# A change to a kernel

A Trainium2 kernel in raw Bass. Each change is traced through the code before it is run; then its result is given, and at the end why.

## The inputs

From the reference program:

~~~python
kernel_name = 'mk_cond_seq_d1_seqx_r2_a1fec1'
~~~

The reference program's inputs, by name, type and shape:

~~~text
x: float32 [32, 128, 512]
cond_1024: float32 [32, 512]
mask_BxSxSx11_ik0: int32 [32, 128, 128, 11]
L0_cond_W_self: float32 [512, 1024]
L0_cond_b_self: float32 [512]
L0_cond_w_bias: float32 [11]
L0_cond_b_bias: float32 []
L0_cond_Wq: float32 [2, 512, 512]
L0_cond_bq: float32 [2, 512]
L0_cond_Wk: float32 [2, 512, 512]
L0_cond_bk: float32 [2, 512]
L0_cond_Wout: float32 [2, 16, 32, 512]
L0_cond_bout: float32 [2, 512]
~~~

## The kernel

This version passes the check below. Parts that the changes do not touch are left out, as marked.

~~~python
from contextlib import ExitStack
import numpy as np
import concourse.bass as bass
from concourse import mybir
F32 = mybir.dt.float32
F32R = mybir.dt.float32r
I32 = mybir.dt.int32
ALU = mybir.AluOpType
ACT = mybir.ActivationFunctionType
AX_X = mybir.AxisListType.X
P = 128
NEG = -9000000000000000.0
def cond_gat_kernel(nc, xkT, xrT, xT, condT, member, adj, WvT, WqqT, b_self, w_bias, b_bias, WqT, bq, WkT, bk,
                    WoT, bout, v_dram, out):
    B, _, FC, N = xT.shape
    F = FC * P
    G, _, _, GB, R = xrT.shape
    L = w_bias.shape[1]
    M = N - R
    MP, DH, D = 32, 32, 2
    HP = F // (2 * DH)
    NB = N // 32
    TOK, REST, KT = GB * N, GB * R, B * M
    KH = KT // 2
    BH = B // 2
    KB = KT // P
    SCALE = float(1.0 / np.sqrt(DH))
    assert HP == 2 * FC and KT % P == 0 and 4 * MP == P and KH <= 512
    with ExitStack() as ctx:
        def sb(name, shape, dt=F32, where=ctx):
            return where.enter_context(nc.sbuf_tensor(name, shape, dt))
        def sem(name):
            return ctx.enter_context(nc.semaphore(name))
        wv_hi, wv_lo = sb("wv_hi", [P, FC, F], F32R), sb("wv_lo", [P, FC, F], F32R)
        kT = sb("kT", [P, HP, KT])
        sf_kv = sb("sf_kv", [P, FC, KT])
        cvec = sb("cvec", [P, F], F32R)
        onehot = sb("onehot", [P, KT], F32R)
        ones = sb("ones", [P, P])
        ind = sb("ind", [P, B])
        cond_sb = sb("cond_sb", [P, FC, P])
        bself_c, bq_c, bk_c = sb("bself_c", [P, FC]), sb("bq_c", [P, HP]), sb("bk_c", [P, HP])
# ... lines 43 to 49 left out
        comb_c = [sb(f"comb_c{k}", [P, NB * M]) for k in range(2)]
        comb = [sb(f"comb{k}", [P, GB, NB * M]) for k in range(2)]
# ... lines 52 to 61 left out
        with ExitStack() as first:
            kv_hi, kv_lo = sb("kv_hi", [P, FC, KT], F32R, first), sb("kv_lo", [P, FC, KT], F32R, first)
        qT = sb("qT", [P, HP, TOK])
        x_res = sb("x_res", [P, 2, FC, N])
        with ExitStack() as first:
            wk_hi, wk_lo = sb("wk_hi", [P, FC, 2 * F], F32R, first), sb("wk_lo", [P, FC, 2 * F], F32R, first)
        k_bd = sb("k_bd", [P, HP, GB, P])
        v_bd = sb("v_bd", [P, GB, HP, 2 * DH])
        with ExitStack() as first:
            v_out = [sb(f"v_out{k}", [P, 2 * F], F32, first)[:, 0:F] for k in range(2)]
        wT = [sb(f"wT{k}", [P, HP, N]) for k in range(2)]
        SLOTS = 10
        with ExitStack() as first:
            stage = [sb(f"stage{k}", [P, F], F32, first) for k in range(SLOTS)]
        s = [sb(f"s{k}", [P, HP * NB, 32]) for k in range(3)]
        w = [sb(f"w{k}", [P, HP * NB, 32]) for k in range(2)]
        psum = ctx.enter_context(nc.psum_tensor("psum", [P, 8, 512], F32))
        bank = [psum[:, k, :] for k in range(8)]
        aff = [psum[:, 3:5, :], psum[:, 5:7, :]]
        out_ps = bank[7]
        stage_full = [sem(f"stage_full{k}") for k in range(SLOTS)]
        xk_full = [sem(f"xk_full{c}") for c in range(FC + 1)]
        cond_full, small_full, bout_full = sem("cond_full"), sem("small_full"), sem("bout_full")
        raw_full = [sem(f"raw_full{k}") for k in range(2)]
        adj_full, comb_full = sem("adj_full"), [sem(f"comb_full{k}") for k in range(2)]
        v_out_free = [sem(f"v_out_free{k}") for k in range(2)]
        v_full = sem("v_full")
        xres_full = [sem(f"xres_full{k}") for k in range(2)]
        stored = [sem(f"stored{k}") for k in range(2)]
        ones_ready, onehot_zeroed = sem("ones_ready"), sem("onehot_zeroed")
        k_zeroed, v_zeroed, w_zeroed, w_preset = sem("k_zeroed"), sem("v_zeroed"), sem("w_zeroed"), sem("w_preset")
        w_rounded, w_split = sem("w_rounded"), sem("w_split")
        xk_rounded, xk_split = sem("xk_rounded"), sem("xk_split")
        xk_paired, xk_summed, kv_sums_done, kv_onehot = sem("xk_paired"), sem("xk_summed"), sem("kv_sums_done"), sem("kv_onehot")
        cond_done, cond_rounded, cond_split = sem("cond_done"), sem("cond_rounded"), sem("cond_split")
        bk_scaled = sem("bk_scaled")
        kv_mm, kv_kept, kv_rounded, kv_split = sem("kv_mm"), sem("kv_kept"), sem("kv_rounded"), sem("kv_split")
        key_mm, key_kept = sem("key_mm"), sem("key_kept")
        val_mm, val_kept = sem("val_mm"), sem("val_kept")
        x_rounded, x_split, x_paired, x_summed = sem("x_rounded"), sem("x_split"), sem("x_paired"), sem("x_summed")
        sums_done, onehot_done = sem("sums_done"), sem("onehot_done")
        sf_mm, sf_kept, sf_rounded, sf_split, kv_filled = sem("sf_mm"), sem("sf_kept"), sem("sf_rounded"), sem("sf_split"), sem("kv_filled")
        q_mm, q_kept = sem("q_mm"), sem("q_kept")
        kbd_done = sem("kbd_done")
        adj_step, comb_done = sem("adj_step"), sem("comb_done")
        aff_done, s_done, s_added, s_maxed, s_shifted, s_exped = (sem("aff_done"), sem("s_done"), sem("s_added"),
                                                                  sem("s_maxed"), sem("s_shifted"), sem("s_exped"))
        s_summed, s_inverted, w_done, wt_done = sem("s_summed"), sem("s_inverted"), sem("w_done"), sem("wt_done")
        pv_done, sf_added, result_done = sem("pv_done"), sem("sf_added"), sem("result_done")
        SMALLS = 6
        NKV, NKEY, NVAL = 2 * FC, 2 * HP, D * KB
        WV, WQQ, WK, WO, WQ = 0, 4, 8, 16, 24
        LOADS = 32
        def split_index(load):
            return load if load < WQQ else load - FC
        def key_unit(i):
            pair, k = divmod(i, 4)
            return 2 * pair + k % 2, k // 2
        def early_bank(u):
            return u % 6
        def early_freed(u):
            if u < NKV:
                return kv_rounded, u + 1
            if u < NKV + NKEY:
                return key_kept, u - NKV + 1
            return val_kept, u - NKV - NKEY + 1
        MAIN = [("sum", 0, 0)]
# ... lines 129 to 131 left out
        def main_bank(u):
            return bank[MAIN.index(u) % 3]
        def main_freed(u):
            kind, g, o = u
            if kind == "sum":
                return onehot_done, g + 1
            if kind == "self":
                return sf_rounded, g * FC + o + 1
            return q_kept, g * HP + o + 1
        block = ctx.enter_context(nc.Block())
        @block.sync
        def _(sp):
            def load_weight(i):
# ... lines 145 to 161 left out
                else:
                    half, c = divmod(i - WQ, FC)
                    src = WqT[c * P:(c + 1) * P, half * F:(half + 1) * F]
                sp.dma_start(stage[slot][:], src).then_inc(stage_full[slot], 16)
            def load_raw(g, h):
                if g > 0:
                    sp.wait_ge(x_split, (g - 1) * 2 + h + 1)
                    sp.wait_ge(x_paired, (g - 1) * 2 + h + 1)
                sp.dma_start(x_raw[:, h].rearrange("p c (b r) -> p c b r", b=2),
                             xrT[g, :, :, 2 * h:2 * h + 2, :]).then_inc(raw_full[h], 16)
            def load_adj(g, k):
                if g * 2 + k > 0:
                    sp.wait_ge(adj_step, (g * 2 + k - 1) * 5 + 3)
                sp.dma_start(adj_sb[:].rearrange("p a l -> p (a l)"), adj[g, k]).then_inc(adj_full, 16)
            def spread_comb(g, k):
                sp.wait_ge(comb_done, g * 2 + k + 1)
                if g > 1:
                    sp.wait_ge(s_added, (g - 1) * GB)
                for d in range(D):
                    for b2 in range(2):
                        for e in range(2):
                            dst, src = (2 * d + e) * MP, (2 * d + b2) * MP
                            sp.dma_start(comb[g % 2][dst:dst + MP, 2 * k + b2, :], comb_c[k][src:src + MP, :]
                                         ).then_inc(comb_full[g % 2], 16)
            def load_values(g):
                if g > 0:
                    sp.wait_ge(pv_done, g * GB)
                for d in range(D):
                    for e in range(2):
                        row = (2 * d + e) * MP
                        for b in range(GB):
                            at = (g * GB + b) * M
                            sp.dma_start(v_bd[row:row + M, b, :, e * DH:(e + 1) * DH],
                                         v_dram[at:at + M, d, :].rearrange("m (h f) -> m h f", h=HP)
                                         [:, :, e * DH:(e + 1) * DH]).then_inc(v_full, 16)
            def load_res(g, b):
                i = g * GB + b
                if i >= 2:
                    sp.wait_ge(stored[b % 2], i // 2 * 16)
                sp.dma_start(x_res[:, b % 2], xT[i]).then_inc(xres_full[b % 2], 16)
            def store(g, b):
                i = g * GB + b
                sp.wait_ge(result_done, i + 1)
                sp.dma_start(out[i], x_res[:, b % 2]).then_inc(stored[b % 2], 16)
            for c in range(FC):
                sp.dma_start(xk_raw[:, c, 0:KH], xkT[0, :, c, :]).then_inc(xk_full[c], 16)
                load_weight(WV + c)
            sp.dma_start(cond_sb[:], condT.rearrange("(c p) b -> p c b", p=P)).then_inc(cond_full, 16)
            for c in range(FC):
                load_weight(WQQ + c)
            sp.dma_start(xk_raw[:, :, KH:KT], xkT[1]).then_inc(xk_full[FC], 16)
            sp.dma_start(ind[:], member).then_inc(small_full, 16)
            sp.dma_start(bself_c[:], b_self).then_inc(small_full, 16)
# ... lines 215 to 229 left out
            spread_comb(0, 1)
            load_raw(1, 0)
            load_raw(1, 1)
            for i in range(NVAL):
                d, r = divmod(i, KB)
                sp.wait_ge(val_kept, i + 1)
                sp.dma_start(v_dram[r * P:(r + 1) * P, d, :], v_out[i % 2]).then_inc(v_out_free[i % 2], 16)
            load_res(0, 0)
            load_res(0, 1)
            sp.wait_ge(v_zeroed, 1)
            for d in range(D):
                for e in range(2):
                    row = (2 * d + e) * MP + M
                    sp.dma_start(v_bd[row:row + 1, :, :, e * DH:(e + 1) * DH].rearrange("o b h g -> o (b h) g"),
                                 bout[d, e:e + 1]).then_inc(bout_full, 16)
            for k in range(2):
                sp.wait_ge(v_out_free[k], 16 * (NVAL // 2))
            load_values(0)
            for g in range(G):
                if g > 0:
                    load_res(g, 0)
# ... lines 251 to 271 left out
        def _(pe):
            def three_pass(ps, a_hi, a_lo, b_hi, b_lo, ready=None, close=True):
                for c in range(FC):
                    if ready is not None:
                        ready(c)
                    nc.tensor.matmul(ps, a_hi(c), b_hi(c), start=(c == 0), stop=False)
                    nc.tensor.matmul(ps, a_hi(c), b_lo(c), start=False, stop=False)
                    mm = nc.tensor.matmul(ps, a_lo(c), b_hi(c), start=False, stop=(close and c == FC - 1))
                return mm
            def early(u):
                if u >= 6:
                    pe.wait_ge(*early_freed(u - 6))
                return bank[early_bank(u)]
            def kv_main(h, o, ready=None):
                cols, toks = slice(o * P, (o + 1) * P), slice(h * KH, (h + 1) * KH)
                three_pass(early(h * FC + o)[:, 0:KH], lambda c: wv_hi[:, c, cols], lambda c: wv_lo[:, c, cols],
                           lambda c: xk_hi[:, c, toks], lambda c: xk_lo[:, c, toks], ready, close=False)
            def kv_cond(h, o):
                if o == 0:
                    pe.wait_ge(cond_split, 1)
                    pe.wait_ge(kv_onehot, h + 1)
                nc.tensor.matmul(bank[early_bank(h * FC + o)][:, 0:KH], cvec[:, o * P:(o + 1) * P],
                                 onehot[:, h * KH:(h + 1) * KH], start=False, stop=True).then_inc(kv_mm, 1)
            def kv_sums(h):
                pe.wait_ge(xk_summed, h + 1)
                if h == 0:
                    pe.wait_ge(ones_ready, 1)
                else:
                    pe.wait_ge(kv_onehot, 1)
                nc.tensor.matmul(bank[6][:, 0:KH], ones[:], x_pair[:, 0:KH], start=True, stop=True
                                 ).then_inc(kv_sums_done, 1)
            def split_of(load):
                return lambda c: pe.wait_ge(w_split, split_index(load) + c + 1)
            def first_ready(c):
                pe.wait_ge(xk_split, c + 1)
                pe.wait_ge(w_split, split_index(WV) + c + 1)
            kv_main(0, 0, first_ready)
            kv_main(0, 1)
            kv_main(0, 2)
            kv_sums(0)
            pe.wait_ge(cond_full, 16)
            for c in range(FC):
                pe.wait_ge(stage_full[WQQ + c], 16)
                mm = nc.tensor.matmul(bank[7], cond_sb[:, c, :], stage[WQQ + c][:], start=(c == 0), stop=(c == FC - 1))
            mm.then_inc(cond_done, 1)
# ... lines 317 to 343 left out
            def fresh(u):
                i = MAIN.index(u)
                if i >= 3:
                    pe.wait_ge(*main_freed(MAIN[i - 3]))
                else:
                    last = max(v for v in range(NKV + NKEY + NVAL) if early_bank(v) == i)
                    pe.wait_ge(*early_freed(last))
                return main_bank(u)
            def sums(g):
                ps = fresh(("sum", g, 0))
                pe.wait_ge(x_summed, (g + 1) * 2)
                nc.tensor.matmul(ps[:, 0:REST], ones[:], x_sum[:], start=True, stop=True).then_inc(sums_done, 1)
            def self_features(g, o):
                ps = fresh(("self", g, o))[:, 0:REST]
                cols = slice(o * P, (o + 1) * P)
                if o == 0:
                    pe.wait_ge(x_split, (g + 1) * 2)
                three_pass(ps, lambda c: wv_hi[:, c, cols], lambda c: wv_lo[:, c, cols],
                           lambda c: x_hi[:, c, :], lambda c: x_lo[:, c, :], close=False)
                if o == 0:
                    pe.wait_ge(onehot_done, g + 1)
                nc.tensor.matmul(ps, cvec[:, cols], onehot[:, 0:REST], start=False, stop=True).then_inc(sf_mm, 1)
            def queries(g, o):
                ps = fresh(("query", g, o))
                cols = slice(o * P, (o + 1) * P)
                if o == 0:
                    pe.wait_ge(sf_split, (g + 1) * FC)
                three_pass(ps, lambda c: wq_hi[:, c, cols], lambda c: wq_lo[:, c, cols],
                           lambda c: sf_hi[:, c].rearrange("p b n -> p (b n)"),
                           lambda c: sf_lo[:, c].rearrange("p b n -> p (b n)"),
                           split_of(WQ + o // FC * FC) if g == 0 and o % FC == 0 else None).then_inc(q_mm, 1)
            def scores(g, b):
                i = g * GB + b
                if b == 0:
                    pe.wait_ge(kbd_done, (g + 1) * 4)
                    pe.wait_ge(q_kept, (g + 1) * HP)
                if i >= 2:
                    pe.wait_ge(s_done, i - 1)
                else:
                    pe.wait_ge(val_kept, NVAL)
                for hp in range(HP):
                    mm = nc.tensor.matmul(aff[b % 2][:, hp // 4, hp % 4 * N:(hp % 4 + 1) * N], k_bd[:, hp, b, :],
                                          qT[:, hp, b * N:(b + 1) * N], start=True, stop=True)
                mm.then_inc(aff_done, 1)
            def attend(g, b):
                i = g * GB + b
                pe.wait_ge(wt_done, i + 1)
                if b == 0:
                    pe.wait_ge(v_full, (g + 1) * 16 * 4 * GB)
                    if g == 0:
                        pe.wait_ge(bout_full, 64)
                if i > 0:
                    pe.wait_ge(sf_added, i)
                for hp in range(HP):
                    rows = slice(hp % 2 * 2 * DH, (hp % 2 + 1) * 2 * DH)
                    mm = nc.tensor.matmul(out_ps[rows, hp // 2 * N:(hp // 2 + 1) * N], v_bd[:, b, hp, :],
                                          wT[i % 2][:, hp, :], start=True, stop=True)
                mm.then_inc(pv_done, 1)
            sums(0)
            for o in range(FC):
                self_features(0, o)
            for o in range(HP - 1):
                queries(0, o)
# ... lines 407 to 434 left out
        def _(act):
            def round_weight(i):
                act.wait_ge(stage_full[i % SLOTS], (i // SLOTS + 1) * 16)
                nc.scalar.activation(weight_hi(i), stage[i % SLOTS][:], ACT.Copy).then_inc(w_rounded, 1)
            def weight_hi(i):
                if i < WQQ:
                    return wv_hi[:, i, :]
                if i < WO:
                    half, c = divmod(i - WK, FC)
                    return wk_hi[:, c, half * F:(half + 1) * F]
                if i < WQ:
                    return wo_hi[(i - WO) // FC][:, (i - WO) % FC, :]
                half, c = divmod(i - WQ, FC)
                return wq_hi[:, c, half * F:(half + 1) * F]
            def kv_out(u):
                h, o = divmod(u, FC)
                toks = slice(h * KH, (h + 1) * KH)
                act.wait_ge(kv_mm, u + 1)
                ps = bank[early_bank(u)][:, 0:KH]
                nc.scalar.activation(sf_kv[:, o, toks], ps, ACT.Identity, bias=bself_c[:, o:o + 1]).then_inc(kv_kept, 1)
                nc.scalar.activation(kv_hi[:, o, toks], ps, ACT.Identity, bias=bself_c[:, o:o + 1]).then_inc(kv_rounded, 1)
            def key_out(i):
                hp, h = key_unit(i)
                act.wait_ge(key_mm, i + 1)
                nc.scalar.activation(kT[:, hp, h * KH:(h + 1) * KH], bank[early_bank(NKV + i)][:, 0:KH], ACT.Identity,
                                     bias=bk_c[:, hp:hp + 1], scale=SCALE).then_inc(key_kept, 1)
            def value_out(i):
                act.wait_ge(val_mm, i + 1)
                if i >= 2:
                    act.wait_ge(v_out_free[i % 2], i // 2 * 16)
                nc.scalar.activation(v_out[i % 2], bank[early_bank(NKV + NKEY + i)], ACT.Copy).then_inc(val_kept, 1)
            def round_x(g, h):
                act.wait_ge(raw_full[h], (g + 1) * 16)
                if g > 0:
                    act.wait_ge(sf_mm, g * FC)
                nc.scalar.activation(x_hi[:, :, h * 2 * R:(h + 1) * 2 * R], x_raw[:, h], ACT.Copy).then_inc(x_rounded, 1)
            def fill_kv(g):
                src = sf_kv[:, :, g * GB * M:(g + 1) * GB * M].rearrange("p c (b m) -> p c b m", b=GB)
                if g == 0:
                    act.wait_ge(val_mm, NVAL)
                else:
                    act.wait_ge(q_mm, g * HP)
                if g > 1:
                    act.wait_ge(result_done, (g - 1) * GB)
                nc.scalar.activation(sf[g % 2][:, :, :, 0:M], src, ACT.Copy).then_inc(kv_filled, 1)
                nc.scalar.activation(sf_hi[:, :, :, 0:M], src, ACT.Copy).then_inc(kv_filled, 1)
            def self_out(g, o):
                act.wait_ge(sf_mm, g * FC + o + 1)
                ps = main_bank(("self", g, o))[:, 0:REST].rearrange("p (b r) -> p b r", b=GB)
                nc.scalar.activation(sf[g % 2][:, o, :, M:N], ps, ACT.Identity, bias=bself_c[:, o:o + 1]).then_inc(sf_kept, 1)
                nc.scalar.activation(sf_hi[:, o, :, M:N], ps, ACT.Identity, bias=bself_c[:, o:o + 1]).then_inc(sf_rounded, 1)
            def query_out(g, o):
                act.wait_ge(q_mm, g * HP + o + 1)
                if o == 0 and g > 0:
                    act.wait_ge(aff_done, g * GB)
                nc.scalar.activation(qT[:, o, :], main_bank(("query", g, o)), ACT.Identity, bias=bq_c[:, o:o + 1]
                                     ).then_inc(q_kept, 1)
            def place_keys(g):
                if g == 0:
                    act.wait_ge(k_zeroed, 1)
                else:
                    act.wait_ge(aff_done, g * GB)
                for j in range(4):
                    rows = slice(j * MP, (j + 1) * MP)
                    nc.scalar.activation(k_bd[rows, :, :, j * MP:j * MP + M],
                                         kT[rows, :, g * GB * M:(g + 1) * GB * M].rearrange("p h (b m) -> p h b m", b=GB),
                                         ACT.Copy).then_inc(kbd_done, 1)
            def exponent(g, b):
                i = g * GB + b
                act.wait_ge(s_shifted, i + 1)
                nc.scalar.activation(s[i % 3][:, :, 0:M], s[i % 3][:, :, 0:M], ACT.Exp).then_inc(s_exped, 1)
            for c in range(FC):
                act.wait_ge(xk_full[c], 16)
                nc.scalar.activation(xk_hi[:, c, 0:KH], xk_raw[:, c, 0:KH], ACT.Copy).then_inc(xk_rounded, 1)
                round_weight(WV + c)
            act.wait_ge(xk_full[FC], 16)
            nc.scalar.activation(xk_hi[:, :, KH:KT], xk_raw[:, :, KH:KT], ACT.Copy).then_inc(xk_rounded, 1)
            round_weight(WK)
            round_weight(WK + 1)
            act.wait_ge(cond_done, 1)
            nc.scalar.activation(cvec[:], bank[7], ACT.Copy).then_inc(cond_rounded, 1)
            round_weight(WK + 2)
            round_weight(WK + 3)
# ... lines 518 to 521 left out
            for u in range(FC, NKV):
                kv_out(u)
                if u < NKV - 1:
                    round_weight(WK + 5 + u - FC)
            act.wait_ge(bk_scaled, 1)
            for i in range(NKEY):
                key_out(i)
                if i % 2 == 0:
                    round_weight(WO + i // 2)
            round_x(0, 0)
            round_x(0, 1)
            for i in range(NVAL):
                value_out(i)
                if i < 8:
                    round_weight(WQ + i)
            place_keys(0)
            fill_kv(0)
            for o in range(FC):
                self_out(0, o)
            query_out(0, 0)
            query_out(0, 1)
            round_x(1, 0)
# ... lines 544 to 548 left out
            for g in range(G):
# ... lines 550 to 556 left out
                self_out(n, 1)
                exponent(g, 0)
                self_out(n, 2)
                exponent(g, 1)
                self_out(n, 3)
                exponent(g, 2)
                place_keys(n)
                query_out(n, 0)
                query_out(n, 1)
                exponent(g, 3)
                query_out(n, 2)
                query_out(n, 3)
                if n + 1 < G:
# ... lines 570 to 577 left out
        def _(dve):
            def split_weight(i):
                j = split_index(i)
                dve.wait_ge(w_rounded, j + 1)
                if i < WQQ:
                    lo, hi = wv_lo[:, i, :], wv_hi[:, i, :]
                elif i < WO:
                    half, c = divmod(i - WK, FC)
                    lo, hi = wk_lo[:, c, half * F:(half + 1) * F], wk_hi[:, c, half * F:(half + 1) * F]
                elif i < WQ:
                    lo, hi = wo_lo[(i - WO) // FC][:, (i - WO) % FC, :], wo_hi[(i - WO) // FC][:, (i - WO) % FC, :]
                else:
                    half, c = divmod(i - WQ, FC)
                    lo, hi = wq_lo[:, c, half * F:(half + 1) * F], wq_hi[:, c, half * F:(half + 1) * F]
                nc.vector.tensor_tensor(lo, stage[i % SLOTS][:], hi.bitcast(F32), ALU.subtract).then_inc(w_split, 1)
            def kv_mark(h):
                dve.wait_ge(kv_sums_done, h + 1)
                if h == 0:
                    dve.wait_ge(small_full, 16 * SMALLS)
                nc.vector.scalar_tensor_tensor(
                    out=onehot[:, h * KH:(h + 1) * KH].rearrange("p (b m) -> p b m", m=M),
                    in0=bank[6][:, 0:KH].rearrange("p (b m) -> p b m", m=M), scalar=0.0,
                    in1=ind[:, h * BH:(h + 1) * BH].unsqueeze(2).broadcast_to([P, BH, M]),
                    op0=ALU.not_equal, op1=ALU.mult).then_inc(kv_onehot, 1)
            def kv_low(u):
                h, o = divmod(u, FC)
                toks = slice(h * KH, (h + 1) * KH)
                dve.wait_ge(kv_rounded, u + 1)
                dve.wait_ge(kv_kept, u + 1)
                nc.vector.tensor_tensor(kv_lo[:, o, toks], sf_kv[:, o, toks], kv_hi[:, o, toks].bitcast(F32),
                                        ALU.subtract).then_inc(kv_split, 1)
            def combine(g, k):
                i = g * 2 + k
                if i >= 2:
                    dve.wait_ge(comb_full[(g - 1) % 2], ((g - 1) // 2 * 16 + (k + 1) * 8) * 16)
                dve.wait_ge(adj_full, (i + 1) * 16)
                nc.vector.tensor_reduce(count[:], adj_sb[:], AX_X, ALU.add).then_inc(adj_step, 1)
                dve.wait_ge(adj_step, i * 5 + 1)
                nc.vector.tensor_tensor(adj_sb[:].bitcast(F32), adj_sb[:],
                                        wb_r[:].unsqueeze(1).broadcast_to([P, NB * M, L]), ALU.mult).then_inc(adj_step, 1)
                dve.wait_ge(adj_step, i * 5 + 2)
                nc.vector.tensor_reduce(comb_c[k][:], adj_sb[:].bitcast(F32), AX_X, ALU.add).then_inc(adj_step, 1)
                nc.vector.tensor_scalar(count[:], count[:], 0.0, NEG, ALU.is_le, ALU.mult).then_inc(adj_step, 1)
                dve.wait_ge(adj_step, i * 5 + 4)
                nc.vector.scalar_tensor_tensor(out=comb_c[k][:], in0=comb_c[k][:], scalar=bb_r[:, 0:1], in1=count[:],
                                               op0=ALU.add, op1=ALU.add).then_inc(comb_done, 1)
                dve.wait_ge(comb_done, i + 1)
                dve.nop().then_inc(adj_step, 1)
            def mark(g):
                dve.wait_ge(sums_done, g + 1)
                if g > 0:
                    dve.wait_ge(sf_mm, g * FC)
                else:
                    dve.wait_ge(kv_mm, NKV)
                nc.vector.scalar_tensor_tensor(
                    out=onehot[:, 0:REST].rearrange("p (b r) -> p b r", b=GB),
                    in0=main_bank(("sum", g, 0))[:, 0:REST].rearrange("p (b r) -> p b r", b=GB), scalar=0.0,
                    in1=ind[:, g * GB:(g + 1) * GB].unsqueeze(2).broadcast_to([P, GB, R]),
                    op0=ALU.not_equal, op1=ALU.mult).then_inc(onehot_done, 1)
            def self_low(g, o):
                dve.wait_ge(sf_rounded, g * FC + o + 1)
                dve.wait_ge(kv_filled, (g + 1) * 2)
                nc.vector.tensor_tensor(sf_lo[:, o], sf[g % 2][:, o], sf_hi[:, o].bitcast(F32), ALU.subtract
                                        ).then_inc(sf_split, 1)
            def turn_scores(g, b):
                i = g * GB + b
                dve.wait_ge(aff_done, i + 1)
                if i >= 3:
                    dve.wait_ge(w_done, i - 2)
                else:
                    dve.wait_ge(w_split, LOADS - FC)
                nc.vector.transpose(s[i % 3][:].rearrange("p a m -> p (a m)"), aff[b % 2].rearrange("p a n -> p (a n)")
                                    ).then_inc(s_done, 1)
            def top(g, b):
                i = g * GB + b
                dve.wait_ge(s_added, i + 1)
                nc.vector.tensor_reduce(t_red[i % 3][:], s[i % 3][:, :, 0:M], AX_X, ALU.max).then_inc(s_maxed, 1)
            def total(g, b):
                i = g * GB + b
                dve.wait_ge(s_exped, i + 1)
                nc.vector.tensor_reduce(t_red[i % 3][:], s[i % 3][:, :, 0:M], AX_X, ALU.add).then_inc(s_summed, 1)
                dve.wait_ge(s_summed, i + 1)
                nc.vector.reciprocal(t_red[i % 3][:], t_red[i % 3][:]).then_inc(s_inverted, 1)
            def turn_weights(g, b):
                i = g * GB + b
                dve.wait_ge(w_done, i + 1)
                if i >= 2:
                    dve.wait_ge(pv_done, i - 1)
                else:
                    dve.wait_ge(v_out_free[i], 16 * (NVAL // 2))
                nc.vector.transpose(wT[i % 2][:].rearrange("p h n -> p (h n)"), w[i % 2][:].rearrange("p a m -> p (a m)")
                                    ).then_inc(wt_done, 1)
            def result(g, b):
                i = g * GB + b
                dve.wait_ge(pv_done, i + 1)
                own = sf[g % 2][:, :, b, :]
                nc.vector.tensor_tensor(own, out_ps.rearrange("p (c n) -> p c n", c=FC), own, ALU.add).then_inc(sf_added, 1)
                dve.wait_ge(sf_added, i + 1)
                dve.wait_ge(xres_full[b % 2], (i // 2 + 1) * 16)
                slot = x_res[:, b % 2]
                nc.vector.scalar_tensor_tensor(out=slot, in0=own, scalar=0.0, in1=slot, op0=ALU.max, op1=ALU.add
                                               ).then_inc(result_done, 1)
            for c in range(FC):
                split_weight(WV + c)
            dve.wait_ge(small_full, 16 * SMALLS)
            nc.vector.tensor_scalar(bk_c[:], bk_c[:], SCALE, None, ALU.mult).then_inc(bk_scaled, 1)
            kv_mark(0)
            dve.wait_ge(cond_rounded, 1)
            nc.vector.tensor_tensor(cvec[B:2 * B, :], bank[7][B:2 * B, :], cvec[B:2 * B, :].bitcast(F32), ALU.subtract
# ... lines 687 to 762 left out
        def _(pool):
            def x_low(g, h):
                cols = slice(h * 2 * R, (h + 1) * 2 * R)
                pool.wait_ge(x_rounded, g * 2 + h + 1)
                nc.gpsimd.tensor_tensor(x_lo[:, :, cols], x_raw[:, h], x_hi[:, :, cols].bitcast(F32), ALU.subtract
                                        ).then_inc(x_split, 1)
                pair = x_pair[:, 0:4 * R].rearrange("p (c t) -> p c t", c=2)
                i = g * 2 + h
                if i > 0:
                    pool.wait_ge(x_summed, i)
                else:
                    pool.wait_ge(kv_sums_done, 2)
                nc.gpsimd.tensor_tensor(pair, x_raw[:, h, 0:2], x_raw[:, h, 2:4], ALU.add).then_inc(x_paired, 1)
                pool.wait_ge(x_paired, i + 1)
                if g > 0:
                    pool.wait_ge(sums_done, g)
                nc.gpsimd.tensor_tensor(x_sum[:, cols], pair[:, 0], pair[:, 1], ALU.add).then_inc(x_summed, 1)
            def add_comb(g, b):
                i = g * GB + b
                pool.wait_ge(s_done, i + 1)
                if b == 0:
                    pool.wait_ge(comb_full[g % 2], (g // 2 + 1) * 16 * 16)
                view = s[i % 3][:, :, 0:M].rearrange("p (h q) m -> p h q m", h=HP)
                nc.gpsimd.tensor_tensor(
                    view, view,
                    comb[g % 2][:, b, :].rearrange("p (q m) -> p q m", q=NB).unsqueeze(1).broadcast_to([P, HP, NB, M]),
                    ALU.add).then_inc(s_added, 1)
            def shift(g, b):
                i = g * GB + b
                pool.wait_ge(s_maxed, i + 1)
                nc.gpsimd.tensor_tensor(s[i % 3][:, :, 0:M], s[i % 3][:, :, 0:M],
                                        t_red[i % 3][:].unsqueeze(2).broadcast_to([P, HP * NB, M]),
                                        ALU.subtract).then_inc(s_shifted, 1)
            def normalise(g, b):
                i = g * GB + b
                pool.wait_ge(s_inverted, i + 1)
                if i >= 2:
                    pool.wait_ge(wt_done, i - 1)
                nc.gpsimd.tensor_tensor(w[i % 2][:, :, 0:M], s[i % 3][:, :, 0:M],
                                        t_red[i % 3][:].unsqueeze(2).broadcast_to([P, HP * NB, M]),
                                        ALU.mult).then_inc(w_done, 1)
# ... lines 804 to 809 left out
            for h in range(2):
                cols = slice(h * KH, (h + 1) * KH)
                if h == 1:
                    pool.wait_ge(xk_rounded, FC + 1)
                    nc.gpsimd.tensor_tensor(xk_lo[:, :, cols], xk_raw[:, :, cols], xk_hi[:, :, cols].bitcast(F32),
                                            ALU.subtract).then_inc(xk_split, 1)
                    pool.wait_ge(kv_sums_done, 1)
                nc.gpsimd.tensor_tensor(pair, xk_raw[:, 0:2, cols], xk_raw[:, 2:4, cols], ALU.add).then_inc(xk_paired, 1)
                pool.wait_ge(xk_paired, h + 1)
                nc.gpsimd.tensor_tensor(pair[:, 0], pair[:, 0], pair[:, 1], ALU.add).then_inc(xk_summed, 1)
            x_low(0, 0)
            x_low(0, 1)
            pool.wait_ge(key_mm, NKEY)
            nc.gpsimd.memset(k_bd[:], 0.0).then_inc(k_zeroed, 1)
            nc.gpsimd.memset(v_bd[:], 0.0).then_inc(v_zeroed, 1)
            pool.wait_ge(w_split, LOADS - FC)
            for k in range(2):
                nc.gpsimd.memset(w[k][:], 0.0).then_inc(w_zeroed, 1)
            pool.wait_ge(w_zeroed, 2)
            for k in range(2):
                nc.gpsimd.memset(w[k][:, :, M:M + 1], 1.0).then_inc(w_preset, 1)
            pool.wait_ge(w_preset, 2)
            x_low(1, 0)
            x_low(1, 1)
# ... lines 834 to 850 left out
_GROUPS = 8
def kernel(**inputs):
# ... lines 853 to 865 left out
    Wout, bout = _np.asarray(inputs["L0_cond_Wout"]), _np.asarray(inputs["L0_cond_bout"])
    B, N, F = x.shape
    G, GB, M = _GROUPS, B // _GROUPS, 20
    D, L = Wq.shape[0], adj.shape[-1]
    FC, HP = F // 128, F // 64
    xT = x.reshape(B, N, FC, 128).transpose(0, 3, 2, 1)
    xk = x[:, :M].reshape(2, B // 2 * M, FC, 128).transpose(0, 3, 2, 1)
    xr = x[:, M:].reshape(G, GB, N - M, FC, 128).transpose(0, 4, 3, 1, 2)
    both = _np.stack([adj[:, :, :M, :], adj[:, :M, :, :].transpose(0, 2, 1, 3)], axis=1)
    both = both.reshape(G, 2, 2, D, N // 32, 32, M, L).transpose(0, 1, 3, 2, 5, 4, 6, 7)
    both = both.reshape(G, 2, 128, N // 32 * M * L)
    def by_pair(a):
        return a.reshape(D, HP, 2, 32).transpose(0, 2, 3, 1).reshape(128, HP)
    def pair_columns(a):
        return a.reshape(D, HP, 2, 32, F).transpose(4, 1, 0, 2, 3).reshape(F, D * F)
    member = _np.zeros((128, B), _np.float32)
    for _i in range(B):
        member[_i, _i] = member[B + _i, _i] = 1.0
    cond4 = _np.zeros((F, 128), _np.float32)
    cond4[:, :B] = cond.T
    cond4[:, B:2 * B] = cond.T
    bout2 = bout.reshape(D, 1, HP, 2, 32).transpose(0, 3, 1, 2, 4)
    bout2 = _np.broadcast_to(bout2, (D, 2, GB, HP, 32)).reshape(D, 2, GB * HP, 32)
    named = {
        "xkT": xk, "xrT": xr, "xT": xT, "condT": cond4, "member": member, "adj": both,
        "WvT": W_self[:, :F].T, "WqqT": W_self[:, F:].T,
        "b_self": b_self.reshape(FC, 128).T, "w_bias": w_bias.reshape(1, L), "b_bias": b_bias.reshape(1, 1),
        "WqT": pair_columns(Wq), "bq": by_pair(bq), "WkT": pair_columns(Wk), "bk": by_pair(bk),
        "WoT": Wout.reshape(D, F, F).transpose(0, 2, 1),
        "bout": bout2,
    }
    nc = _bacc.Bacc("TRN2", target_bir_lowering=False, num_devices=1, dynamic_dma_scratch_size=1024)
    arrays, args = {}, []
    for name, a in named.items():
        a = _np.ascontiguousarray(a)
        arrays[f"in_{name}_dram"] = a
        args.append(nc.dram_tensor(f"in_{name}_dram", a.shape, _mybir.dt.from_np(a.dtype), kind="ExternalInput").ap())
    args.append(nc.dram_tensor("v_dram", (B * M, D, F), _mybir.dt.float32, kind="Internal").ap())
    args.append(nc.dram_tensor("out_dram", xT.shape, _mybir.dt.float32, kind="ExternalOutput").ap())
    cond_gat_kernel(nc, *args)
    r = _run(nc, [arrays], core_ids=[0])
    return _np.ascontiguousarray(r.results[0]["out_dram"].transpose(0, 3, 2, 1)).reshape(B, N, F)
~~~

## The check

Each version is built for the chip and then run in the instruction-level simulator with its race detector on. The run must end, and the outputs must be finite and agree with the reference within bounds. A version can fail by a data race, a semaphore race, a deadlock, NaN or inf, wrong values, a read of memory that it has not written, or a refusal by the build. The simulator fills memory that was never written with NaN and refuses most reads of bytes that still belong to an earlier tile.

## Change 1, to the kernel above

~~~diff
--- before.py
+++ after.py
@@ -22,7 +22,6 @@
     NB = N // 32
     TOK, REST, KT = GB * N, GB * R, B * M
     KH = KT // 2
-    BH = B // 2
     KB = KT // P
     SCALE = float(1.0 / np.sqrt(DH))
     assert HP == 2 * FC and KT % P == 0 and 4 * MP == P and KH <= 512
@@ -65,7 +64,8 @@
         x_res = sb("x_res", [P, 2, FC, N])
         with ExitStack() as first:
             wk_hi, wk_lo = sb("wk_hi", [P, FC, 2 * F], F32R, first), sb("wk_lo", [P, FC, 2 * F], F32R, first)
-        k_bd = sb("k_bd", [P, HP, GB, P])
+        s = [sb(f"s{k}", [P, HP * NB, 32]) for k in range(3)]
+        spare = sb("spare", [P, 2 * F])
         v_bd = sb("v_bd", [P, GB, HP, 2 * DH])
         with ExitStack() as first:
             v_out = [sb(f"v_out{k}", [P, 2 * F], F32, first)[:, 0:F] for k in range(2)]
@@ -73,7 +73,6 @@
         SLOTS = 10
         with ExitStack() as first:
             stage = [sb(f"stage{k}", [P, F], F32, first) for k in range(SLOTS)]
-        s = [sb(f"s{k}", [P, HP * NB, 32]) for k in range(3)]
         w = [sb(f"w{k}", [P, HP * NB, 32]) for k in range(2)]
         psum = ctx.enter_context(nc.psum_tensor("psum", [P, 8, 512], F32))
         bank = [psum[:, k, :] for k in range(8)]
@@ -89,7 +88,7 @@
         xres_full = [sem(f"xres_full{k}") for k in range(2)]
         stored = [sem(f"stored{k}") for k in range(2)]
         ones_ready, onehot_zeroed = sem("ones_ready"), sem("onehot_zeroed")
-        k_zeroed, v_zeroed, w_zeroed, w_preset = sem("k_zeroed"), sem("v_zeroed"), sem("w_zeroed"), sem("w_preset")
+        v_zeroed, w_zeroed, w_preset = sem("v_zeroed"), sem("w_zeroed"), sem("w_preset")
         w_rounded, w_split = sem("w_rounded"), sem("w_split")
         xk_rounded, xk_split = sem("xk_rounded"), sem("xk_split")
         xk_paired, xk_summed, kv_sums_done, kv_onehot = sem("xk_paired"), sem("xk_summed"), sem("kv_sums_done"), sem("kv_onehot")
@@ -102,7 +101,6 @@
         sums_done, onehot_done = sem("sums_done"), sem("onehot_done")
         sf_mm, sf_kept, sf_rounded, sf_split, kv_filled = sem("sf_mm"), sem("sf_kept"), sem("sf_rounded"), sem("sf_split"), sem("kv_filled")
         q_mm, q_kept = sem("q_mm"), sem("q_kept")
-        kbd_done = sem("kbd_done")
         adj_step, comb_done = sem("adj_step"), sem("comb_done")
         aff_done, s_done, s_added, s_maxed, s_shifted, s_exped = (sem("aff_done"), sem("s_done"), sem("s_added"),
                                                                   sem("s_maxed"), sem("s_shifted"), sem("s_exped"))
@@ -177,23 +175,23 @@
                 sp.wait_ge(comb_done, g * 2 + k + 1)
                 if g > 1:
                     sp.wait_ge(s_added, (g - 1) * GB)
-                for d in range(D):
-                    for b2 in range(2):
-                        for e in range(2):
-                            dst, src = (2 * d + e) * MP, (2 * d + b2) * MP
-                            sp.dma_start(comb[g % 2][dst:dst + MP, 2 * k + b2, :], comb_c[k][src:src + MP, :]
-                                         ).then_inc(comb_full[g % 2], 16)
+                for b2 in range(2):
+                    for e in range(2):
+                        sp.dma_start(comb[g % 2][e * 2 * MP:(e + 1) * 2 * MP, 2 * k + b2, :],
+                                     comb_c[k][b2 * 2 * MP:(b2 + 1) * 2 * MP, :]).then_inc(comb_full[g % 2], 16)
+            def v_slot(e, d, odd):
+                row = (2 * (e ^ odd) + d) * MP
+                return v_bd[row:row + MP].rearrange("p b (h q) f -> p (b h) q f", q=2)[:, :, odd, e * DH:(e + 1) * DH]
             def load_values(g):
                 if g > 0:
                     sp.wait_ge(pv_done, g * GB)
                 for d in range(D):
                     for e in range(2):
-                        row = (2 * d + e) * MP
-                        for b in range(GB):
-                            at = (g * GB + b) * M
-                            sp.dma_start(v_bd[row:row + M, b, :, e * DH:(e + 1) * DH],
-                                         v_dram[at:at + M, d, :].rearrange("m (h f) -> m h f", h=HP)
-                                         [:, :, e * DH:(e + 1) * DH]).then_inc(v_full, 16)
+                        for odd in range(2):
+                            sp.dma_start(v_slot(e, d, odd)[0:M],
+                                         v_dram[d, e, odd].rearrange("(m b) c -> m b c", b=B)
+                                         [:, g * GB:(g + 1) * GB, :].rearrange("m b (h f) -> m (b h) f", f=DH)
+                                         ).then_inc(v_full, 16)
             def load_res(g, b):
                 i = g * GB + b
                 if i >= 2:
@@ -233,15 +231,15 @@
             for i in range(NVAL):
                 d, r = divmod(i, KB)
                 sp.wait_ge(val_kept, i + 1)
-                sp.dma_start(v_dram[r * P:(r + 1) * P, d, :], v_out[i % 2]).then_inc(v_out_free[i % 2], 16)
+                sp.dma_start(v_dram[d, :, :, r * P:(r + 1) * P, :].rearrange("e q p c -> p (e q) c"),
+                             v_out[i % 2].rearrange("p (k c) -> p k c", k=4)).then_inc(v_out_free[i % 2], 16)
             load_res(0, 0)
             load_res(0, 1)
             sp.wait_ge(v_zeroed, 1)
             for d in range(D):
                 for e in range(2):
-                    row = (2 * d + e) * MP + M
-                    sp.dma_start(v_bd[row:row + 1, :, :, e * DH:(e + 1) * DH].rearrange("o b h g -> o (b h) g"),
-                                 bout[d, e:e + 1]).then_inc(bout_full, 16)
+                    for odd in range(2):
+                        sp.dma_start(v_slot(e, d, odd)[M:M + 1], bout[d, e, odd:odd + 1]).then_inc(bout_full, 16)
             for k in range(2):
                 sp.wait_ge(v_out_free[k], 16 * (NVAL // 2))
             load_values(0)
@@ -375,29 +373,31 @@
             def scores(g, b):
                 i = g * GB + b
                 if b == 0:
-                    pe.wait_ge(kbd_done, (g + 1) * 4)
                     pe.wait_ge(q_kept, (g + 1) * HP)
                 if i >= 2:
                     pe.wait_ge(s_done, i - 1)
                 else:
                     pe.wait_ge(val_kept, NVAL)
                 for hp in range(HP):
-                    mm = nc.tensor.matmul(aff[b % 2][:, hp // 4, hp % 4 * N:(hp % 4 + 1) * N], k_bd[:, hp, b, :],
-                                          qT[:, hp, b * N:(b + 1) * N], start=True, stop=True)
+                    cols = slice(hp // 2 * N, (hp // 2 + 1) * N)
+                    for j in range(4):
+                        to = (j ^ (hp % 2 * 2)) * MP
+                        mm = nc.tensor.matmul(aff[b % 2][to:to + M, hp % 2, cols], kT[j * MP:(j + 1) * MP, hp, i * M:(i + 1) * M],
+                                              qT[j * MP:(j + 1) * MP, hp, b * N:(b + 1) * N], start=True, stop=True)
                 mm.then_inc(aff_done, 1)
             def attend(g, b):
                 i = g * GB + b
                 pe.wait_ge(wt_done, i + 1)
                 if b == 0:
-                    pe.wait_ge(v_full, (g + 1) * 16 * 4 * GB)
+                    pe.wait_ge(v_full, (g + 1) * 16 * 8)
                     if g == 0:
-                        pe.wait_ge(bout_full, 64)
+                        pe.wait_ge(bout_full, 16 * 8)
                 if i > 0:
                     pe.wait_ge(sf_added, i)
                 for hp in range(HP):
                     rows = slice(hp % 2 * 2 * DH, (hp % 2 + 1) * 2 * DH)
                     mm = nc.tensor.matmul(out_ps[rows, hp // 2 * N:(hp // 2 + 1) * N], v_bd[:, b, hp, :],
-                                          wT[i % 2][:, hp, :], start=True, stop=True)
+                                          wT[i % 2][:, hp % 2 * (HP // 2) + hp // 2, :], start=True, stop=True)
                 mm.then_inc(pv_done, 1)
             sums(0)
             for o in range(FC):
@@ -456,8 +456,9 @@
             def key_out(i):
                 hp, h = key_unit(i)
                 act.wait_ge(key_mm, i + 1)
-                nc.scalar.activation(kT[:, hp, h * KH:(h + 1) * KH], bank[early_bank(NKV + i)][:, 0:KH], ACT.Identity,
-                                     bias=bk_c[:, hp:hp + 1], scale=SCALE).then_inc(key_kept, 1)
+                dst = kT[:, hp, :].rearrange("p (b m) -> p m b", m=M)[:, h * (M // 2):(h + 1) * (M // 2), :]
+                nc.scalar.activation(dst, bank[early_bank(NKV + i)][:, 0:KH].rearrange("p (m b) -> p m b", b=B),
+                                     ACT.Identity, bias=bk_c[:, hp:hp + 1], scale=SCALE).then_inc(key_kept, 1)
             def value_out(i):
                 act.wait_ge(val_mm, i + 1)
                 if i >= 2:
@@ -469,7 +470,7 @@
                     act.wait_ge(sf_mm, g * FC)
                 nc.scalar.activation(x_hi[:, :, h * 2 * R:(h + 1) * 2 * R], x_raw[:, h], ACT.Copy).then_inc(x_rounded, 1)
             def fill_kv(g):
-                src = sf_kv[:, :, g * GB * M:(g + 1) * GB * M].rearrange("p c (b m) -> p c b m", b=GB)
+                src = sf_kv[:].rearrange("p c (m b) -> p c b m", b=B)[:, :, g * GB:(g + 1) * GB, :]
                 if g == 0:
                     act.wait_ge(val_mm, NVAL)
                 else:
@@ -489,16 +490,6 @@
                     act.wait_ge(aff_done, g * GB)
                 nc.scalar.activation(qT[:, o, :], main_bank(("query", g, o)), ACT.Identity, bias=bq_c[:, o:o + 1]
                                      ).then_inc(q_kept, 1)
-            def place_keys(g):
-                if g == 0:
-                    act.wait_ge(k_zeroed, 1)
-                else:
-                    act.wait_ge(aff_done, g * GB)
-                for j in range(4):
-                    rows = slice(j * MP, (j + 1) * MP)
-                    nc.scalar.activation(k_bd[rows, :, :, j * MP:j * MP + M],
-                                         kT[rows, :, g * GB * M:(g + 1) * GB * M].rearrange("p h (b m) -> p h b m", b=GB),
-                                         ACT.Copy).then_inc(kbd_done, 1)
             def exponent(g, b):
                 i = g * GB + b
                 act.wait_ge(s_shifted, i + 1)
@@ -534,7 +525,6 @@
                 value_out(i)
                 if i < 8:
                     round_weight(WQ + i)
-            place_keys(0)
             fill_kv(0)
             for o in range(FC):
                 self_out(0, o)
@@ -560,7 +550,6 @@
                 exponent(g, 1)
                 self_out(n, 3)
                 exponent(g, 2)
-                place_keys(n)
                 query_out(n, 0)
                 query_out(n, 1)
                 exponent(g, 3)
@@ -595,9 +584,9 @@
                 if h == 0:
                     dve.wait_ge(small_full, 16 * SMALLS)
                 nc.vector.scalar_tensor_tensor(
-                    out=onehot[:, h * KH:(h + 1) * KH].rearrange("p (b m) -> p b m", m=M),
-                    in0=bank[6][:, 0:KH].rearrange("p (b m) -> p b m", m=M), scalar=0.0,
-                    in1=ind[:, h * BH:(h + 1) * BH].unsqueeze(2).broadcast_to([P, BH, M]),
+                    out=onehot[:, h * KH:(h + 1) * KH].rearrange("p (m b) -> p m b", b=B),
+                    in0=bank[6][:, 0:KH].rearrange("p (m b) -> p m b", b=B), scalar=0.0,
+                    in1=ind[:].unsqueeze(1).broadcast_to([P, M // 2, B]),
                     op0=ALU.not_equal, op1=ALU.mult).then_inc(kv_onehot, 1)
             def kv_low(u):
                 h, o = divmod(u, FC)
@@ -609,7 +598,7 @@
             def combine(g, k):
                 i = g * 2 + k
                 if i >= 2:
-                    dve.wait_ge(comb_full[(g - 1) % 2], ((g - 1) // 2 * 16 + (k + 1) * 8) * 16)
+                    dve.wait_ge(comb_full[(g - 1) % 2], ((g - 1) // 2 * 8 + (k + 1) * 4) * 16)
                 dve.wait_ge(adj_full, (i + 1) * 16)
                 nc.vector.tensor_reduce(count[:], adj_sb[:], AX_X, ALU.add).then_inc(adj_step, 1)
                 dve.wait_ge(adj_step, i * 5 + 1)
@@ -781,7 +770,7 @@
                 i = g * GB + b
                 pool.wait_ge(s_done, i + 1)
                 if b == 0:
-                    pool.wait_ge(comb_full[g % 2], (g // 2 + 1) * 16 * 16)
+                    pool.wait_ge(comb_full[g % 2], (g // 2 + 1) * 8 * 16)
                 view = s[i % 3][:, :, 0:M].rearrange("p (h q) m -> p h q m", h=HP)
                 nc.gpsimd.tensor_tensor(
                     view, view,
@@ -820,7 +809,6 @@
             x_low(0, 0)
             x_low(0, 1)
             pool.wait_ge(key_mm, NKEY)
-            nc.gpsimd.memset(k_bd[:], 0.0).then_inc(k_zeroed, 1)
             nc.gpsimd.memset(v_bd[:], 0.0).then_inc(v_zeroed, 1)
             pool.wait_ge(w_split, LOADS - FC)
             for k in range(2):
@@ -869,29 +857,29 @@
     D, L = Wq.shape[0], adj.shape[-1]
     FC, HP = F // 128, F // 64
     xT = x.reshape(B, N, FC, 128).transpose(0, 3, 2, 1)
-    xk = x[:, :M].reshape(2, B // 2 * M, FC, 128).transpose(0, 3, 2, 1)
+    xk = x[:, :M].transpose(1, 0, 2).reshape(2, M // 2 * B, FC, 128).transpose(0, 3, 2, 1)
     xr = x[:, M:].reshape(G, GB, N - M, FC, 128).transpose(0, 4, 3, 1, 2)
     both = _np.stack([adj[:, :, :M, :], adj[:, :M, :, :].transpose(0, 2, 1, 3)], axis=1)
-    both = both.reshape(G, 2, 2, D, N // 32, 32, M, L).transpose(0, 1, 3, 2, 5, 4, 6, 7)
+    both = both.reshape(G, 2, 2, D, N // 32, 32, M, L).transpose(0, 1, 2, 3, 5, 4, 6, 7)
     both = both.reshape(G, 2, 128, N // 32 * M * L)
     def by_pair(a):
-        return a.reshape(D, HP, 2, 32).transpose(0, 2, 3, 1).reshape(128, HP)
+        return a.reshape(D, HP, 2, 32).transpose(2, 0, 3, 1).reshape(128, HP)
     def pair_columns(a):
-        return a.reshape(D, HP, 2, 32, F).transpose(4, 1, 0, 2, 3).reshape(F, D * F)
+        return a.reshape(D, HP, 2, 32, F).transpose(4, 1, 2, 0, 3).reshape(F, D * F)
     member = _np.zeros((128, B), _np.float32)
     for _i in range(B):
         member[_i, _i] = member[B + _i, _i] = 1.0
     cond4 = _np.zeros((F, 128), _np.float32)
     cond4[:, :B] = cond.T
     cond4[:, B:2 * B] = cond.T
-    bout2 = bout.reshape(D, 1, HP, 2, 32).transpose(0, 3, 1, 2, 4)
-    bout2 = _np.broadcast_to(bout2, (D, 2, GB, HP, 32)).reshape(D, 2, GB * HP, 32)
+    bout2 = bout.reshape(D, 1, HP // 2, 2, 2, 32).transpose(0, 4, 3, 1, 2, 5)
+    bout2 = _np.broadcast_to(bout2, (D, 2, 2, GB, HP // 2, 32)).reshape(D, 2, 2, GB * HP // 2, 32)
     named = {
         "xkT": xk, "xrT": xr, "xT": xT, "condT": cond4, "member": member, "adj": both,
         "WvT": W_self[:, :F].T, "WqqT": W_self[:, F:].T,
         "b_self": b_self.reshape(FC, 128).T, "w_bias": w_bias.reshape(1, L), "b_bias": b_bias.reshape(1, 1),
         "WqT": pair_columns(Wq), "bq": by_pair(bq), "WkT": pair_columns(Wk), "bk": by_pair(bk),
-        "WoT": Wout.reshape(D, F, F).transpose(0, 2, 1),
+        "WoT": Wout.reshape(D, HP // 2, 2, 2, 32, F).transpose(0, 5, 3, 2, 1, 4).reshape(D, F, F),
         "bout": bout2,
     }
     nc = _bacc.Bacc("TRN2", target_bir_lowering=False, num_devices=1, dynamic_dma_scratch_size=1024)
@@ -900,7 +888,7 @@
         a = _np.ascontiguousarray(a)
         arrays[f"in_{name}_dram"] = a
         args.append(nc.dram_tensor(f"in_{name}_dram", a.shape, _mybir.dt.from_np(a.dtype), kind="ExternalInput").ap())
-    args.append(nc.dram_tensor("v_dram", (B * M, D, F), _mybir.dt.float32, kind="Internal").ap())
+    args.append(nc.dram_tensor("v_dram", (D, 2, 2, B * M, F // 4), _mybir.dt.float32, kind="Internal").ap())
     args.append(nc.dram_tensor("out_dram", xT.shape, _mybir.dt.float32, kind="ExternalOutput").ap())
     cond_gat_kernel(nc, *args)
     r = _run(nc, [arrays], core_ids=[0])
~~~

### Trace

1. The hunks, in order.
- `BH` is dropped.
- `k_bd` (SBUF) goes. `s[0..2]` and a `spare` tile take its place, and `s` leaves the stage area.
- `k_zeroed` and `kbd_done` go.
- `spread_comb` uses 4 DMAs of 64 partitions.
- `v_slot`, `load_values` and the `bout` loads use a new quadrant layout, with 8 DMAs each. `v_dram` is reshaped.
- `scores` issues four K=32, M=20 matmuls per `hp` straight from `kT` into `aff` (banks 3 to 6).
- `attend` has new counts and a new `wT` block index.
- `key_out`, `fill_kv` and `kv_mark` use (m b) token order. `place_keys` is removed.
- `combine` and `add_comb` get new `comb_full` counts.
- The pool memset of `k_bd` is removed.
- The host layouts of xk, adj, Wq/Wk, Wout and bout change.

2. Sizes. `KH` covers half of B*M. `M=20` and `_GROUPS=8`, and `xT` with `FC=4` gives F=512, HP=8. `TOK` fills one query bank and `aff` holds HP*N = 1024 columns, so N=128, NB=4, R=108. GB=4 gives B=32, KT=640, KH=320. Then NKV=8, NKEY=16, NVAL=10.

3. SBUF placement. `k_bd` took 8*4*128*4 = 16384 B. `s` takes 3*4096 = 12288 B and `spare` 4096 B, which is 16384 B again, so `v_bd`, `v_out` and `wT` keep their addresses. The stage peak of 20480 B is unchanged.

4. Do `s` and `w` overwrite live bytes? `s` now lies over `wk_hi`. Its readers are the key matmuls and the DVE splits. `turn_scores` waits `aff_done`, posted by a later matmul on PE, and matmuls complete in program order. It also waits `w_split, LOADS - FC` for i<3. `w` now lies over stage0 to stage3, and pool waits `w_split, LOADS - FC` = 28 before its memset, when every load has been rounded and split. Both are ordered.

5. Who guarantees `kT` now that `kbd_done` is gone? Value unit u=29 waits `early_freed(23)` = (`key_kept`, 16), so PE has seen all 16 key writes before `scores`. `kT` is never rewritten. `qT` is still guarded by `q_kept` and, for the rewrite, by `aff_done`.

6. `key_out`: the destination view is [P, 10, 32] with m step 1 and b step 20, and the source bank view is [P, 10, 32]. For h=1 it covers m 10..19. `scores` reads `kT[..., i*M:(i+1)*M]`, batch i. Agrees.

7. Row and column tiles. For hp=0, j=0..3 go to quadrants 0..3 of the first bank. For hp=1, j=0 goes to 2, 1 to 3, 2 to 0 and 3 to 1, in the second bank. Can two row tiles meet in one bank and quadrant? Bank 3 (or 5) quadrant q is always fed by row tile q, and bank 4 (or 6) quadrant q by q^2, since the bank is `hp % 2`. The Trainium skill's PSUM page names the collision for different row tiles in one bank × quadrant and lets different column tiles share a bank. Starts of 0/32/64/96 are legal for these operands of 32 and 20 partitions. One increment on the last matmul is sound, because matmuls finish in program order.

8. Head layout. `pair_columns` gives partition e*64 + d*32 + f, so j=2e+d. The target quadrant is 2(e^odd)+d, the same as the row in `v_slot`. The score block is `hp%2*4 + hp//2`, exactly what `attend` indexes. For hp=5, d=1, e=0, the quadrant is 3 and the block 6; `v_slot(0,1,1)` starts at row 96. Agrees.

9. Comb. `both` is now b2, d, r on partitions. Each half of 64 rows is copied to e=0 and e=1, so quadrant 2e+d holds direction d. Increments per group: 2*4*16 = 128, matching `add_comb`'s `8 * 16`. `combine(1,0)` waits 64 and `combine(1,1)` waits 128; `combine(7,1)` waits (3*8+8)*16 = 512 on `comb_full[0]`, after groups 0, 2, 4 and 6. Counts hold.

10. Values. The WoT columns are (e, odd, hp//2, f). `v_out` splits into 4 pieces of 128, stored in `v_dram[d, e, odd, token]`. The load view is [20, 16, 32] on both sides: b stride 128 and h stride 32 merge in DRAM, b stride 512 and h stride 128 merge in `v_bd`. Eight DMAs give 128 per group, as `attend` waits. `bout` has 8 DMAs of [1, 16, 32] for 128. They follow `v_zeroed`, and loads follow `v_out_free`.

11. `kv_mark`: [P, 10, 32] in all operands, `ind` broadcast over m. `fill_kv`: [P, 4, 4, 20] on both sides. Both match the host's (m, b) order of xk.

12. What do the smaller score matmuls leave unwritten? The old `k_bd[:, hp, b, :]` had 128 columns, so all 128 partitions of `aff` were written, zeros included. The new output is `aff[b % 2][to:to + M, ...]`, only partitions 0..19 of each quadrant. `turn_scores` still transposes `aff[b % 2].rearrange("p a n -> p (a n)")`, all 128 partitions × 1024 columns. So partitions 20..31 of each quadrant must come from an earlier writer.

13. Earlier writers. Value units are 24..33, banks 0,1,2,3,4,5,0,1,2,3, each read over 512 columns by `value_out`. Banks 3, 4 and 5 are therefore full of finite stale numbers, ordered by `val_kept`. Bank 6 is the second half of `aff[1]`. `early_bank` is u%6 and `main_bank` is i%3, so neither reaches it. Its only printed writer is `kv_sums`, into `bank[6][:, 0:KH]`, columns 0..319. Columns 320..511 at partitions 20..31, 52..63, 84..95 and 116..127 have no printed writer. Lines 317 to 343 and 687 to 762 are left out and might hold one; the diff adds none.

14. Followed to the failure. At i=1, `scores(0,1)` fills bank 6 for hp 1,3,5,7, partitions 0..19 of each quadrant. The skill's PSUM page says inactive partitions of a written quadrant keep their data, here the simulator's NaN. `turn_scores(0,1)` then reads those bytes and puts them in `s[1][:, :, 20:32]`, blocks with hp>=5 and part of hp=5's neighbour block.

15. Would the values spread? `add_comb`, `top`, `shift`, `exponent`, `total` and `normalise` all stop at `0:M`, and `w`'s pad is from the memset. The output would not carry the NaN. The fault is the read itself, which the check forbids.

16. Weighing. The permutations, counts, orderings and tile placement close. What remains is the transpose of bank 6 over bytes never written, met on every schedule at the second batch. The alternative readings are a report as NaN on the way, or a pass if the transpose as a move is tolerated or an unprinted line fills bank 6. The forecast is a refused read of unwritten PSUM.

Verdict before the run: it reads memory that it has not written, or goes out of bounds (chance of passing: 27 in 100).

### Result

The version read memory that it had not written, or went out of bounds.

~~~text
RuntimeError: Attempt to read data for psum tensor psum (id: 1) accessed memory that's partially uninitialized
~~~

## Trying a fix

Steps 12 to 14 found it: the message's `psum` tensor is the one behind `aff[1]`, and "partially uninitialized" fits bank 6, columns 320..511, on the partitions the 20-row score outputs skip. `kv_sums` is the printed place where PE can fill them.

~~~diff
--- before.py
+++ after.py
@@ -295,4 +295,8 @@
                 if h == 0:
                     pe.wait_ge(ones_ready, 1)
+                    width = (512 - KH) // 2
+                    for k in range(2):
+                        nc.tensor.matmul(bank[6][:, KH + k * width:KH + (k + 1) * width], ones[:], ones[:, 0:width],
+                                         start=True, stop=True)
                 else:
                     pe.wait_ge(kv_onehot, 1)
~~~

Two matmuls of 96 columns cover 320..511 on all 128 partitions with finite values; `kv_sums` covers the rest. They read only `ones`, already awaited, and precede the matmul that posts `kv_sums_done`, so no count changes. PE order and `aff_done` put them before `turn_scores`. The padding never enters the `0:M` arithmetic. The main risk is a second fault, such as the tiled score matmuls or a layout slip, hidden behind the first. Chance of passing: 77 in 100.

The patched version passed the check.

The pass confirms the cause: the only added writes go to columns 320..511 of bank 6, and the refused read is gone. It also shows the hidden fault feared in the forecast did not appear in the simulator; the patched version was not run on a chip. The patch cures the read with real writes, adds no wait and keeps the whole change. It costs two extra matmuls on PE; no other printed place needs the mend.

## Why change 1 failed

The rule is the check's own: a read such as this `nc.vector.transpose`'s may cover only bytes that were written. Before the change the zeros in `k_bd` met it, because every score matmul wrote all 128 partitions of its columns, padding rows included.

On a chip the stale words would be harmless: the transpose puts them in `s[...][:, :, 20:32]`, while every printed reader takes `0:M`, and the pads of `w` come from memsets. Only the checker objects (not run on a chip).

The trace in hindsight. The forecast was right, and steps 12 to 14 decided it. Step 14 is false in "blocks with hp>=5 and part of hp=5's neighbour block": columns 320..511 of bank 6 hold the second half of hp=5 and all of hp=7, blocks 26..31 of `s[1]`; hp=6 lies in bank 5. Step 4 is false in "every load has been rounded and split": `LOADS - FC` leaves out the four `WQQ` loads, whose slots 4 to 7 do not lie under `w`. Step 13 rested partly on left-out lines; the runs bear out that nothing in them filled all of those columns, and that the transpose is not tolerated as a mere move. The patched version keeps the new layouts, tile placement and counts, so the simulator accepts them.

To carry over. When matmuls are narrowed to fewer output partitions while a later instruction still reads the whole PSUM region, list for each bank and column range who wrote the remaining partitions before, and include the bank that no other phase fills completely.
